# A change to a kernel

A Trainium2 kernel in raw Bass. Each change is traced through the code before it is run; then its result is given, and at the end why.

## The inputs

From the reference program:

~~~python
kernel_name = 'mk_gnn_ffn_d2_gnn_r8_62f190'
~~~

The reference program's inputs, by name, type and shape:

~~~text
x: float32 [6250, 256]
src: int32 [100000]
dst: int32 [100000]
edge_attr_256: float32 [100000, 256]
L0_gnn_W_f: float32 [256, 128]
L0_gnn_a_src_f: float32 [4, 32]
L0_gnn_a_dst_f: float32 [4, 32]
L0_gnn_b_f: float32 [128]
L0_gnn_W_b: float32 [256, 128]
L0_gnn_a_src_b: float32 [4, 32]
L0_gnn_a_dst_b: float32 [4, 32]
L0_gnn_b_b: float32 [128]
L0_gnn_W_fuse: float32 [256, 256]
L0_gnn_b_fuse: float32 [256]
L0_gnn_gamma: float32 [256]
L0_gnn_beta: float32 [256]
L0_gnn_run_mean: float32 [256]
L0_gnn_run_var: float32 [256]
L0_ffn_Wg: float32 [256, 8]
L0_ffn_bg: float32 [8]
L0_ffn_W1: float32 [8, 256, 512]
L0_ffn_b1: float32 [8, 512]
L0_ffn_W2: float32 [8, 512, 256]
L0_ffn_b2: float32 [8, 256]
L1_gnn_Wq: float32 [256, 256]
L1_gnn_bq: float32 [256]
L1_gnn_Wk: float32 [256, 256]
L1_gnn_bk: float32 [256]
L1_gnn_Wv: float32 [256, 256]
L1_gnn_bv: float32 [256]
L1_gnn_We: float32 [256, 256]
L1_gnn_Ws: float32 [256, 256]
L1_gnn_bs: float32 [256]
L1_ffn_W_fx: float32 [256, 512]
L1_ffn_b_fx: float32 [512]
L1_ffn_W_x: float32 [256, 512]
L1_ffn_b_x: float32 [512]
L1_ffn_W_slice: float32 [64, 64]
L1_ffn_b_slice: float32 [64]
L1_ffn_W_q: float32 [64, 64]
L1_ffn_W_k: float32 [64, 64]
L1_ffn_W_v: float32 [64, 64]
L1_ffn_W_out: float32 [512, 256]
L1_ffn_b_out: float32 [256]
L1_ffn_temperature: float32 [1, 8, 1, 1]
~~~

## The kernel

This version passes the check below. Parts that the changes do not touch are left out, as marked.

~~~python
import concourse.bass as bass
from concourse import mybir
from contextlib import ExitStack
FP32 = mybir.dt.float32
BF16 = mybir.dt.bfloat16
I32 = mybir.dt.int32
ALU = mybir.AluOpType
ACT = mybir.ActivationFunctionType
AX = mybir.AxisListType
P = 128
N, D = 6250, 256
E = 100000
NI = -(-N // P)
NG, GT = 7, 7
assert NG * GT == NI
B = 8
T = 784
EP = P * T
NBLK = T // B
LO = 64
KEYS = P * LO
H, C = 8, 32
DEN, MX = H * C, H * C + H
SW = H * C + 2 * H
TW = 136
BIG = 1.0e30
LN_EPS = BN_EPS = 1e-5
EXP = 8
HID = 512
class Chip:
    def semaphores(self, phase, prefix):
        made = []
        def semaphore(name):
            made.append(self.nc.alloc_semaphore(prefix + name))
            return made[-1]
        def clear():
            self.nc.clear_and_free_semaphores(made)
# ... lines 38 to 43 stand in the diff
    return v[lo:lo + n].rearrange("(a n) -> a n", a=1).to_broadcast([P, n])
def layernorm_stats(c, v, w, x_of, n, sqrt_in, sqrt_out, turn):
    for j in range(n):
        c.nc.vector.bn_stats(w["stats"][:, j, :], x_of(j))
    v.drain()
    for j in range(n):
# ... lines 50 to 55 left out
def constants(c):
    nc = c.nc
    with ExitStack() as s:
        made = s.enter_context(nc.semaphore("const_made"))
        got = s.enter_context(nc.semaphore("x_loaded"))
        zero = s.enter_context(nc.semaphore("pad_zeroed"))
        block = s.enter_context(nc.Block())
        @block.gpsimd
        def _(pool):
# ... lines 65 to 68 left out
            nc.gpsimd.affine_select(out=c.ident[:], in_=c.ident[:], compare_op=ALU.not_equal, fill=1.0,
                                    base=0, pattern=[[-1, P]], channel_multiplier=1)
            nc.gpsimd.affine_select(out=c.tri[:], in_=c.tri[:], compare_op=ALU.is_gt, fill=0.0,
                                    base=0, pattern=[[-1, P]], channel_multiplier=1)
            nc.gpsimd.affine_select(out=c.triT[:], in_=c.triT[:], compare_op=ALU.is_gt, fill=0.0,
                                    base=0, pattern=[[1, P]], channel_multiplier=-1)
            nc.gpsimd.iota(c.cols[:], [[1, P]], base=0, channel_multiplier=0,
                           allow_small_or_imprecise_dtypes=True)
            pool.drain()
            nc.gpsimd.memset(c.one[:], 1.0)
            nc.gpsimd.memset(c.zrow[:], 0.0).then_inc(made, 1)
        @block.vector
        def _(v):
            nc.vector.memset(c.x[96:128, :], 0.0).then_inc(zero, 1)
            v.wait_ge(made, 1)
            nc.vector.tensor_copy(c.identb[:], c.ident[:])
            nc.vector.tensor_copy(c.colsb[:], c.cols[:])
            v.drain()
        @block.sync
        def _(sp):
# ... lines 89 to 98 stand in the diff
        sb = lambda n, shape, dt=FP32: s.enter_context(nc.sbuf_tensor(n, shape, dt))
        sem = lambda n: s.enter_context(nc.semaphore(n))
        pb = lambda n: s.enter_context(nc.psum_tensor(n, [P, 512], FP32))
        W = sb("t_W", [P, 2, 2 * TW])
        av = sb("t_av", [P, 4, 4])
        WT = sb("t_WT", [P, 2, 2, P])
# ... lines 105 to 107 left out
        row = sb("t_row", [P, 2, GT, TW])
        psT = [pb("t_psT0"), pb("t_psT1")]
        psO = [pb("t_psO0"), pb("t_psO1")]
        loaded, zeroed, wt, wtc, wa, ready = (sem("t_" + n) for n in ("ld", "z", "wt", "wtc", "wa", "rdy"))
        vin, root, xr, tr, tc, mm, oc, st = (sem("t_" + n) for n in ("vin", "root", "xr", "tr", "tc", "mm", "oc", "st"))
        block = s.enter_context(nc.Block())
        names = [("L0_gnn_a_src_f", 0), ("L0_gnn_a_dst_f", 1), ("L0_gnn_a_src_b", 2), ("L0_gnn_a_dst_b", 3)]
        @block.sync
        def _(sp):
            for d, name in enumerate(("L0_gnn_W_f", "L0_gnn_W_b")):
                sp.dma_start(W[:, :, d * TW:d * TW + P], A[name].rearrange("(k p) c -> p k c", p=P)).then_inc(loaded, 16)
            sp.wait_ge(zeroed, 1)
            for name, at in names:
                for h in range(4):
                    sp.dma_start(av[h * 32:(h + 1) * 32, at, h:h + 1],
                                 A[name][h:h + 1, :].rearrange("a c -> c a")).then_inc(loaded, 16)
            with sp.Fori(0, NG) as g:
                sp.wait_ge(oc, (g + 1) * GT)
                sp.wait_ge(loaded, 16 * 18)
                for d, tab in enumerate((c.t1, c.t2)):
                    sp.dma_start(tab.rearrange("(p i) w -> p (i w)", i=NI)[:, bass.ds(g * (GT * TW), GT * TW)],
                                 row[:, d, :, :]).then_inc(st, 16)
            sp.wait_ge(st, 32 * NG)
        @block.vector
        def _(v):
            nc.vector.memset(av[:], 0.0).then_inc(zeroed, 1)
            with v.Fori(0, NG) as g:
                layernorm_stats(c, v, w, lambda j: c.x[:, bass.ds((g * GT + j) * D, D)], GT, vin, root, g + 1)
                for j in range(GT):
                    nc.vector.tensor_scalar(xln[:, j, :], c.x[:, bass.ds((g * GT + j) * D, D)], w["mv"][:, j, 0:1],
                                            w["rstd"][:, j:j + 1], ALU.subtract, ALU.mult).then_inc(xr, 1)
                v.wait_ge(tr, (g + 1) * GT)
        @block.scalar
        def _(act):
# ... lines 142 to 152 left out
            with act.Fori(0, NG) as g:
                act.wait_ge(vin, g + 1)
                nc.scalar.activation(w["rstd"][:], w["rstd"][:], ACT.Sqrt).then_inc(root, 1)
                for j in range(GT):
                    act.wait_ge(tr, g * GT + j + 1)
                    nc.scalar.activation(xT[:, :, j * P:(j + 1) * P],
                                         psT[j % 2][:, 0:2 * P].rearrange("p (k n) -> p k n", k=2),
                                         ACT.Copy).then_inc(tc, 1)
                for j in range(GT):
                    act.wait_ge(mm, g * GT + j + 1)
                    nc.scalar.activation(row[:, :, j, :], psO[j % 2][:, 0:2 * TW].rearrange("p (d w) -> p d w", d=2),
                                         ACT.Copy).then_inc(oc, 1)
                act.wait_ge(st, (g + 1) * 32)
        @block.tensor
        def _(pe):
# ... lines 168 to 181 left out
            with pe.Fori(0, NG) as g:
                for j in range(GT):
# ... lines 184 to 186 left out
                    for k in range(2):
                        last = nc.tensor.transpose(psT[j % 2][:, k * P:(k + 1) * P], xln[:, j, k * P:(k + 1) * P], c.ident[:])
                    last.then_inc(tr, 1)
                for j in range(GT):
                    pe.wait_ge(tc, g * GT + j + 1)
                    if j >= 2:
                        pe.wait_ge(oc, g * GT + j - 1)
                    for k in range(2):
                        last = nc.tensor.matmul(psO[j % 2][:, 0:2 * TW], xT[:, k, j * P:(j + 1) * P], W[:, k, :],
# ... lines 196 to 407 stand in the diff
        sb = lambda n, shape, dt=FP32: s.enter_context(nc.sbuf_tensor(n, shape, dt))
        sem = c.semaphores(s, "a_")
        startn = sb("a_start", [P, 2, NI], I32)
        logit = sb("a_logit", [P, 2, NI, 4])
        idx = sb("a_idx", [P, 2, GT], I32)
        rows = sb("a_rows", [P, 2, GT, 4])
        val = sb("a_val", [P, 2, T, 4])
        first = sb("a_first", [P, 2, TW])
        ld, rl, sc, fg, vl, chunk = (sem(n) for n in ("ld", "rl", "sc", "fg", "vl", "chunk"))
        block = s.enter_context(nc.Block())
        @block.sync
        def _(sp):
            for d, (tab, rec) in enumerate(((c.t1, c.rec_d), (c.t2, c.rec_s))):
                sp.dma_start(c.rec[:, d, :, :], rec.rearrange("(p t) w -> p t w", p=P)).then_inc(rl, 16)
                sp.dma_start(startn[:, d, :], c.ends[d][0][0:NI * P].rearrange("(p i) -> p i", i=NI)).then_inc(ld, 16)
                sp.dma_start(logit[:, d, :, :], tab.rearrange("(p i) w -> p i w", i=NI)[:, :, 132:136]).then_inc(ld, 16)
            sp.wait_ge(sc, NG * 2 * GT * 16)
            for d, st in enumerate((c.st_f, c.st_b)):
                sp.dma_start(val[:, d, :, :], st[0:EP, :].rearrange("(p t) w -> p t w", p=P)).then_inc(vl, 16)
            sp.wait_ge(vl, 32)
        @block.gpsimd
        def _(pool):
# ... lines 430 to 441 left out
            for d, (tab, col) in enumerate(((c.t1, 0), (c.t2, 1))):
                pool.indirect_dma_start(first[:, d, :], None, tab,
                                        bass.IndirectOffsetOnAxis(ap=c.rec[:, d, 0, col:col + 1], axis=0)).then_inc(fg, 16)
# ... lines 445 to 463 left out
def edge_pass(c, layer):
    nc, A = c.nc, c.A
    U = 2
    B1 = B + 1
    state = c.state[layer]
    with ExitStack() as s:
        sb = lambda n, shape, dt=FP32: s.enter_context(nc.sbuf_tensor(f"e{layer}_{n}", shape, dt))
        sem = c.semaphores(s, f"e{layer}_")
        pb = lambda n: s.enter_context(nc.psum_tensor(f"e{layer}_{n}", [P, 512], FP32))
# ... lines 473 to 475 left out
        else:
            kv, q, ea = sb("kv", [P, U, B, 512]), sb("q", [P, U, B, D]), sb("ea", [P, U, B, D])
# ... lines 478 to 480 left out
            psT = [pb(f"psT{n}") for n in range(4)]
# ... lines 482 to 490 left out
        ld, gat0, gat1, eg0, eg1, used, exd, cwd, dnd, std, act_st, so0, so1, free, dump, tp, tcp, ep, ed = (
            sem(n) for n in ("ld", "gat0", "gat1", "eg0", "eg1", "used", "exd", "cwd", "dnd", "std", "acts", "so0",
                             "so1", "free", "dump", "tp", "tcp", "ep", "ed"))
        gat, eg, so = [gat0, gat1], [eg0, eg1], [so0, so1]
        block = s.enter_context(nc.Block())
        ngat = 2 * B * 16
        @block.sync
        def _(sp):
# ... lines 499 to 504 left out
            with sp.Fori(0, NBLK // U) as i:
                for u in range(U):
                    blk = i * U + u
# ... lines 508 to 515 left out
        def _(pool):
            pool.sem_inc(used, U)
            with pool.Fori(0, NBLK // U) as i:
                for u in range(U):
                    blk = i * U + u
# ... lines 521 to 538 left out
        def _(v):
# ... lines 540 to 549 left out
            with v.Fori(0, NBLK // U) as i:
                for u in range(U):
                    blk = i * U + u
# ... lines 553 to 665 left out
    hd = H // nd
    wd = hd * C
    with ExitStack() as s:
        sb = lambda n, shape, dt=FP32: s.enter_context(nc.sbuf_tensor(f"j{layer}_{n}", shape, dt))
        sem = c.semaphores(s, f"j{layer}_")
        pb = lambda n: s.enter_context(nc.psum_tensor(f"j{layer}_{n}", [P, 512], FP32))
        nxt = sb("nxt", [P, nd], I32)
        last, opened, key, first, before = (sb(n, [P, nd]) for n in ("last", "open", "key", "first", "before"))
        same, pen = sb("same", [P, nd, P]), sb("pen", [P, nd, P])
        junk = sb("junk", [P, nd, P])
# ... lines 676 to 678 left out
        psK = [pb("psK0"), pb("psK1")]
        psM = [pb("psM0"), pb("psM1")]
        psG = [pb("psG0"), pb("psG1")]
        nz, nl, kd, kr, mr, xd, fd, sd, gd = (sem(n) for n in ("nz", "nl", "kd", "kr", "mr", "xd", "fd", "sd", "gd"))
        block = s.enter_context(nc.Block())
        @block.sync
        def _(sp):
            sp.wait_ge(nz, 1)
            for d, rec in enumerate((c.rec_d, c.rec_s)[0:nd]):
                with nc.allow_non_contiguous_dma("one word of each partition's first record"):
                    sp.dma_start(nxt[0:P - 1, d:d + 1],
                                 rec.rearrange("(p t) w -> p t w", t=T)[1:P, 0, d:d + 1]).then_inc(nl, 16)
            sp.wait_ge(nl, 16 * nd)
# ... lines 692 to 744 left out
        def _(act):
            act.wait_ge(xd, 1)
            nc.scalar.activation(fac[:], fac[:], ACT.Exp).then_inc(fd, 1)
# ... lines 748 to 762 left out
    nc, A = c.nc, c.A
    nd = 2 if layer == 0 else 1
    hd = H // nd
# ... lines 766 to 769 left out
        sb = lambda n, shape, dt=FP32: s.enter_context(nc.sbuf_tensor(f"c{layer}_{n}", shape, dt))
        sem = c.semaphores(s, f"c{layer}_")
        pb = lambda n: s.enter_context(nc.psum_tensor(f"c{layer}_{n}", [P, 512], FP32))
# ... lines 773 to 776 left out
        oh = sb("oh", [P, nd, GT, P])
# ... lines 778 to 785 left out
        num, tmp = sb("num", [P, GT, D]), sb("tmp", [P, GT, D])
        psC = [pb("psC0"), pb("psC1")]
        ld, gat, tl, ohd, cm, ccd, xd, fd, used, tr, tc, mm, fs = (sem(n) for n in (
            "ld", "gat", "tl", "ohd", "cm", "ccd", "xd", "fd", "used", "tr", "tc", "mm", "fs"))
# ... lines 790 to 796 left out
        block = s.enter_context(nc.Block())
# ... lines 798 to 987 left out
def experts(c):
    nc, A = c.nc, c.A
    HC = HID // P
    halves = ((0, 4), (4, 3))
    with ExitStack() as s:
        sb = lambda n, shape, dt=FP32: s.enter_context(nc.sbuf_tensor("m_" + n, shape, dt))
        sem = c.semaphores(s, "m_")
        pb = lambda n: s.enter_context(nc.psum_tensor("m_" + n, [P, 512], FP32))
# ... lines 996 to 1001 left out
        gate, rank, mask = sb("gate", [P, GT, EXP]), sb("rank", [P, GT, EXP]), sb("mask", [P, GT, EXP])
# ... lines 1003 to 1006 left out
        psH = [pb(f"psH{n}") for n in range(HC)]
# ... lines 1008 to 1010 left out
        block = s.enter_context(nc.Block())
# ... lines 1012 to 1024 left out
        def _(pool):
            nc.gpsimd.memset(lower[:], 1.0)
            pool.drain()
            nc.gpsimd.affine_select(out=lower[:], in_=lower[:], compare_op=ALU.is_gt, fill=0.0, base=0,
                                    pattern=[[1, EXP], [-1, EXP]], channel_multiplier=0).then_inc(lw, 1)
# ... lines 1030 to 1131 left out
    nc, A = c.nc, c.A
    with ExitStack() as s:
        sb = lambda n, shape, dt=FP32: s.enter_context(nc.sbuf_tensor("q_" + n, shape, dt))
        sem = c.semaphores(s, "q_")
        pb = lambda n: s.enter_context(nc.psum_tensor("q_" + n, [P, 512], FP32))
# ... lines 1137 to 1140 left out
        psT = [pb("psT0"), pb("psT1")]
# ... lines 1142 to 1144 left out
        block = s.enter_context(nc.Block())
        @block.sync
        def _(sp):
            for n, (wn, bn) in enumerate((("Wq", "bq"), ("Wk", "bk"), ("Wv", "bv"), ("Ws", "bs"))):
                sp.dma_start(wall[:, :, n * D:(n + 1) * D], A["L1_gnn_" + wn].rearrange("(k p) n -> p k n", p=P)).then_inc(ld, 16)
                sp.dma_start(ball[:, n * D:(n + 1) * D], row_bcast(A["L1_gnn_" + bn], 0, D)).then_inc(ld, 16)
            with sp.Fori(0, NG) as g:
                sp.wait_ge(rows, g + 1)
                sp.dma_start(c.q.rearrange("(p i) w -> p (i w)", i=NI)[:, bass.ds(g * (GT * D), GT * D)], qrow[:]).then_inc(st, 16)
                sp.dma_start(c.kv.rearrange("(p i) w -> p (i w)", i=NI)[:, bass.ds(g * (2 * GT * D), 2 * GT * D)],
                             kvrow[:]).then_inc(st, 16)
            sp.wait_ge(st, 32 * NG)
# ... lines 1157 to 1176 left out
        def _(act):
            with act.Fori(0, NG) as g:
                root_and_copies(c, act, w, g, vin, root, tr, tc, psT, xT)
# ... lines 1180 to 1198 left out
        block = s.enter_context(nc.Block())
        @block.sync
        def _(sp):
            sp.dma_start(c.rec[:, 0, :, :], c.rec_d.rearrange("(p t) w -> p t w", p=P)).then_inc(rl, 16)
            sp.wait_ge(rl, 16)
        @block.vector
        def _(v):
            v.wait_ge(rl, 16)
            k = c.rec[:, 0, :, 0]
            nc.vector.memset(c.sep[:, 0, 0:1], 0.0)
            nc.vector.tensor_tensor(c.sep[:, 0, 1:T], k[:, 1:T], k[:, 0:T - 1], ALU.is_equal)
            v.drain()
            nc.vector.tensor_scalar(c.sep[:], c.sep[:], 1.0, BIG, ALU.subtract, ALU.mult)
            v.drain()
SH, SG, SC = 8, 64, 64
SQ = SH * SG // P
def slice_attention(c):
    nc, A = c.nc, c.A
    ones = D
    XW = D + 1
    with ExitStack() as s:
        sb = lambda n, shape, dt=FP32: s.enter_context(nc.sbuf_tensor("f_" + n, shape, dt))
        sem = c.semaphores(s, "f_")
# ... lines 1222 to 1266 left out
            def _(act):
                act.wait_ge(t1, 1)
                for q in range(4):
                    last = nc.scalar.activation(wxT[:, 2 * q:2 * q + 2, :, :].rearrange("p a b c -> p (a b c)"),
                                                psA[q][0:SC, :], ACT.Copy)
                last.then_inc(t1c, 1)
# ... lines 1273 to 1293 left out
        with ExitStack() as s2:
# ... lines 1295 to 1298 left out
            pb2 = lambda n: s2.enter_context(nc.psum_tensor("f2_" + n, [P, 512], FP32))
# ... lines 1300 to 1307 left out
            def _(sp):
                with sp.Fori(0, NG) as g:
                    sp.wait_ge(wrc, (g + 1) * GT)
                    sp.dma_start(c.wT[:, bass.ds(g * (SQ * GT * P), SQ * GT * P)], wtT[:]).then_inc(st, 16)
                sp.wait_ge(st, 16 * NG)
            @block.gpsimd
            def _(pool):
                nc.gpsimd.iota(real[:], [[1, NI]], base=0, channel_multiplier=NI,
                               allow_small_or_imprecise_dtypes=True).then_inc(ri, 1)
# ... lines 1317 to 1349 left out
            def _(act):
                with act.Fori(0, NG) as g:
                    root_and_copies(c, act, w, g, vin, root, tr, tc, psT, xT)
                    act.wait_ge(ex, g + 1)
                    nc.scalar.activation(flat(wt[:]), flat(wt[:]), ACT.Exp).then_inc(exd, 1)
                    for j in range(GT):
                        act.wait_ge(wr, g * GT + j + 1)
                        nc.scalar.activation(wtT[:, :, j * P:(j + 1) * P],
                                             psT[j % 2][:, :].rearrange("p (q n) -> p q n", q=SQ), ACT.Copy).then_inc(wrc, 1)
                    act.wait_ge(st, (g + 1) * 16)
# ... lines 1360 to 1389 left out
        with ExitStack() as s3:
# ... lines 1391 to 1407 left out
            def _(sp):
                for half in range(2):
                    sp.dma_start(sh[:].rearrange("g (q b) w -> g q b w", b=2)[:, :, half, :],
                                 sums[half * SG:(half + 1) * SG, :, :]).then_inc(mv, 16)
                sp.wait_ge(mv, 32)
                sp.wait_ge(back, 9)
                for half in range(2):
                    sp.dma_start(ow[half * SG:(half + 1) * SG, :, :],
                                 owh[:].rearrange("g (q b) w -> g q b w", b=2)[:, :, half, :]).then_inc(fin, 16)
                sp.wait_ge(fin, 32)
# ... lines 1418 to 1458 left out
            def _(act):
                act.wait_ge(back, 5)
                nc.scalar.activation(f3(at[:]), f3(at[:]), ACT.Exp).then_inc(mv, 1)
            @block.vector
            def _(v):
# ... lines 1464 to 1488 left out
                tt(at[:], h3(ps[7][0:SG, :]), hsc(mx[:]), ALU.subtract).then_inc(back, 1)
# ... lines 1490 to 1504 left out
        with ExitStack() as s4:
            wtT = s4.enter_context(nc.sbuf_tensor("f4_wtT", [P, 2, SQ, GT * P], FP32))
            psO = [s4.enter_context(nc.psum_tensor(f"f4_psO{n}", [P, 512], FP32)) for n in range(GT)]
            lw0, lw1, mmd, od, so = (sem("4" + n) for n in ("lw0", "lw1", "mm", "od", "so"))
            lw = [lw0, lw1]
            block = s4.enter_context(nc.Block())
            @block.sync
            def _(sp):
                for g in range(NG):
                    if g >= 2:
                        sp.wait_ge(mmd, g - 1)
# ... lines 1516 to 1524 stand in the diff
                    pe.wait_ge(lw[g % 2], 16 * (g // 2 + 1))
                    if g:
                        pe.wait_ge(od, g)
                    for j in range(GT):
                        for q in range(SQ):
                            last = nc.tensor.matmul(psO[j][:, 0:D], wtT[:, g % 2, q, j * P:(j + 1) * P], ow[:, q, :],
# ... lines 1531 to 1544 left out
def build(nc, A, out):
    c = Chip()
    c.nc, c.A, c.out = nc, A, out
    dram = lambda n, shape, dt=FP32: nc.dram_tensor(n, shape, dt).ap()
    c.t1, c.t2 = dram("t1", (NI * P, TW)), dram("t2", (NI * P, TW))
    c.rec_d, c.rec_s = dram("rec_d", (EP, 4), I32), dram("rec_s", (EP, 4), I32)
# ... lines 1551 to 1556 stand in the diff
        sb = lambda n, shape, dt=FP32: s.enter_context(nc.sbuf_tensor(n, shape, dt))
        c.x = sb("x", [P, NI * D])
        c.ident, c.tri, c.triT, c.cols = (sb(n, [P, P]) for n in ("ident", "tri", "triT", "cols"))
        c.identb, c.colsb = sb("identb", [P, P], BF16), sb("colsb", [P, P], BF16)
# ... lines 1561 to 1566 stand in the diff
        sort_edges(c)
        edges = s.enter_context(ExitStack())
        se = lambda n, shape, dt=FP32: edges.enter_context(nc.sbuf_tensor(n, shape, dt))
        c.rec, c.sep, c.ar = se("rec", [P, 2, T, 4], I32), se("sep", [P, 2, T]), se("ar", [P, T, 8])
        targets_logits(c)
# ... lines 1572 to 1579 left out
        c.rec, c.sep = se("rec1", [P, 1, T, 4], I32), se("sep1", [P, 1, T])
# ... lines 1581 to 1611 left out
~~~

## The check

Each version is built for the chip and then run in the instruction-level simulator with its race detector on. The run must end, and the outputs must be finite and agree with the reference within bounds. A version can fail by a data race, a semaphore race, a deadlock, NaN or inf, wrong values, a read of memory that it has not written, or a refusal by the build. The simulator fills memory that was never written with NaN and refuses most reads of bytes that still belong to an earlier tile. The race detector takes semaphore waits and drains, with what follows from them, as order. Queue order serves between TensorE's matmuls and transposes, except in the row-tile case below; on another engine it does not order a compute instruction's write after an earlier compute instruction's read, whatever the distance. It also counts as data races, when nothing orders them, two engines on one PSUM bank and 32-partition quadrant, reads included; two matmuls from different row tiles of one tiling mode into one bank and quadrant; and two Pool instructions in which different Q7 cores both read or both write the same 16 partitions, the cores being counted from each operand's start partition. A wait on an engine's compute instruction covers its earlier compute instructions. Most reads of SBUF or PSUM bytes last written under another tensor's name are refused, padding included.

## Change 1, to the kernel above

~~~diff
--- before.py
+++ after.py
@@ -38,6 +38,8 @@
             self.nc.all_engine_barrier()
         phase.callback(clear)
         return semaphore
+    def flag_on(self, eng):
+        return eng.value_load(self.flag[0:1, 0:1], min_val=0, max_val=EP)
     def alone(self, eng):
         eng.sem_inc(self.placed, 1)
 def row_bcast(v, lo, n):
@@ -89,10 +91,11 @@
             x = c.A["x"]
             full = (P - 1) * NI
             sp.wait_ge(zero, 1)
-            sp.dma_start(c.x[0:P - 1, :], x[0:full, :].rearrange("(p i) d -> p (i d)", i=NI)).then_inc(got, 16)
+            for p0, p1 in slices_of(0, P - 1):
+                sp.dma_start(c.x[p0:p1, :], x[p0 * NI:p1 * NI, :].rearrange("(p i) d -> p (i d)", i=NI)).then_inc(got, 16)
             sp.dma_start(c.x[P - 1:P, 0:(N - full) * D],
                          x[full:N, :].rearrange("(p i) d -> p (i d)", p=1)).then_inc(got, 16)
-            sp.wait_ge(got, 32)
+            sp.wait_ge(got, 48)
 def layer0_tables(c):
     nc, A = c.nc, c.A
     with ExitStack() as s:
@@ -196,212 +199,268 @@
                                                 start=(k == 0), stop=(k == 1))
                     last.then_inc(mm, 1)
                 pe.wait_ge(oc, (g + 1) * GT)
+def slices_of(p0, p1):
+    return [(p0, 112), (112, p1)]
 def sort_edges(c):
     nc, A = c.nc, c.A
     U = 2
     with ExitStack() as s:
         sb = lambda n, shape, dt=FP32: s.enter_context(nc.sbuf_tensor(n, shape, dt))
-        sem = c.semaphores(s, "s_")
-        pb = lambda n, shape=(P, 512), dt=FP32: s.enter_context(nc.psum_tensor(n, list(shape), dt))
         key = sb("s_key", [P, 2, T], I32)
-        dig = sb("s_dig", [P, 2, 2, T], I32)
-        eid = sb("s_eid", [P, T], I32)
+        dig = sb("s_dig", [P, 2, 2, T + B], I32)
+        rec = sb("s_rec", [P, T, 4], I32)
         oh = sb("s_oh", [P, U, 2, B, P], BF16)
         ol = sb("s_ol", [P, U, 2, B, LO], BF16)
-        keyf = sb("s_kf", [P, U, 2, B])
-        oht = sb("s_oht", [P, 4, P])
-        tab = sb("s_tab", [P, 4, LO])
-        junk = sb("s_junk", [P, P])
-        junk1, junk2 = sb("s_junk1", [P, 2 * B, P], BF16), sb("s_junk2", [P, 2 * B, LO], BF16)
-        rank = sb("s_rank", [P, U, 2, 2, B])
-        posf = sb("s_posf", [P, 2, B])
-        pos = sb("s_pos", [P, U, 2, B], I32)
-        rec = sb("s_rec", [P, U, B, 4], I32)
-        hist, base, tmp = sb("s_hist", [P, 2, LO]), sb("s_base", [P, 2, LO]), sb("s_tmp", [P, LO])
-        tot, offs = sb("s_tot", [P, 2]), sb("s_offs", [P, 2])
-        nid = sb("s_nid", [P, LO])
-        ends = sb("s_ends", [P, 2, 2, LO], I32)
-        psT = [pb(f"s_psT{k}", (P, 1024), BF16) for k in range(2)]
-        psK = [pb(f"s_psK{k}") for k in range(2)]
-        psH = [pb(f"s_psH{k}") for k in range(2)]
-        psR = [pb(f"s_psR{k}") for k in range(2)]
-        kz, kld, made1, used1, hd, hc, off, offc, bd = (sem(n) for n in ("kz", "kld", "m1", "u1", "hd", "hc", "off", "offc", "bd"))
-        made2, tp, tpc, kr, eqd, tbc, lk, lkd, hu, pd, sct0, sct1, rz, wr = (sem(n) for n in (
-            "m2", "tp", "tpc", "kr", "eqd", "tbc", "lk", "lkd", "hu", "pd", "sct0", "sct1", "rz", "wr"))
-        sct = [sct0, sct1]
-        recs_free, ids = sem("recs_free"), sem("ids")
-        block = s.enter_context(nc.Block())
+        base = sb("s_base", [P, 2, LO])
         full = (P - 1) * T
-        def one_hots(v, t0, u):
-            for k in range(2):
-                nc.vector.tensor_tensor(oh[:, u, k, :, :], c.colsb[:, :].unsqueeze(1).to_broadcast([P, B, P]),
-                                        dig[:, k, 0, bass.ds(t0, B)].unsqueeze(2).to_broadcast([P, B, P]), ALU.is_equal)
-                last = nc.vector.tensor_tensor(ol[:, u, k, :, :], c.colsb[:, 0:LO].unsqueeze(1).to_broadcast([P, B, LO]),
-                                               dig[:, k, 1, bass.ds(t0, B)].unsqueeze(2).to_broadcast([P, B, LO]), ALU.is_equal)
-            return last
-        @block.sync
-        def _(sp):
-            sp.wait_ge(kz, 1)
-            for k, name in enumerate(("dst", "src")):
-                a = A[name]
-                sp.dma_start(key[0:P - 1, k, :], a[0:full].rearrange("(p t) -> p t", t=T)).then_inc(kld, 16)
-                sp.dma_start(key[P - 1:P, k, 0:E - full], a[full:E].rearrange("(p t) -> p t", p=1)).then_inc(kld, 16)
-            for a in (c.st_f, c.st_b):
-                sp.dma_start(a[0:EP, :].rearrange("(p t) w -> p (t w)", p=P), c.zrow[:]).then_inc(rz, 16)
-            sp.wait_ge(rz, 32)
-            sp.wait_ge(bd, 1)
-            for k in range(2):
-                for q in range(2):
-                    sp.dma_start(c.ends[k][q].rearrange("(p l) -> p l", l=LO), ends[:, k, q, :]).then_inc(wr, 16)
-            sp.wait_ge(wr, 64)
-            sp.sem_inc(recs_free, U)
-            with sp.Fori(0, NBLK // U) as i:
-                for u in range(U):
-                    sp.wait_ge(sct[u], (i + 1) * (16 * 2 * B))
-                    sp.sem_inc(recs_free, 1)
-        @block.vector
-        def _(v):
-            nc.vector.memset(key[:], N).then_inc(kz, 1)
-            v.wait_ge(kld, 64)
-            nc.vector.tensor_scalar(dig[:, :, 0, :], key[:], 6, None, ALU.logical_shift_right)
-            nc.vector.tensor_scalar(dig[:, :, 1, :], key[:], LO - 1, None, ALU.bitwise_and)
-            v.drain()
-            v.sem_inc(used1, U)
-            with v.Fori(0, NBLK // U) as i:
-                for u in range(U):
-                    v.wait_ge(used1, i * U + u + 1)
-                    one_hots(v, (i * U + u) * B, u).then_inc(made1, 1)
-            v.wait_ge(ids, 1)
-            v.wait_ge(hd, 1)
-            for k in range(2):
-                nc.vector.tensor_copy(hist[:, k, :], psH[k][:, 0:LO])
-            v.drain()
-            for k in range(2):
-                nc.vector.tensor_reduce(tot[:, k:k + 1], hist[:, k, :], AX.X, ALU.add)
-            v.drain()
-            nc.vector.tensor_copy(junk[:, 0:2], tot[:]).then_inc(hc, 1)
-            v.wait_ge(off, 1)
-            nc.vector.tensor_copy(offs[:], psR[0][:, 0:2])
-            v.drain()
-            nc.vector.memset(tmp[:], 0.0)
-            v.drain()
-            for k in range(2):
-                nc.vector.tensor_tensor_scan(base[:, k, :], hist[:, k, :], tmp[:], offs[:, k:k + 1], ALU.add, ALU.add)
-            v.drain()
-            for k in range(2):
-                nc.vector.tensor_scalar(tmp[:], hist[:, k, :], 0.5, None, ALU.is_ge)
-                nc.vector.tensor_scalar(junk[:, 0:LO], base[:, k, :], -1.0 - EP, None, ALU.add)
-                nc.vector.tensor_tensor(base[:, k, :], base[:, k, :], hist[:, k, :], ALU.subtract)
-                v.drain()
-                nc.vector.tensor_tensor(junk[:, 0:LO], junk[:, 0:LO], tmp[:], ALU.mult)
-                nc.vector.tensor_tensor(junk[:, LO:2 * LO], base[:, k, :], nid[:], ALU.subtract)
-                v.drain()
-                nc.vector.tensor_scalar(ends[:, k, 1, :], junk[:, 0:LO], float(EP), None, ALU.add)
-                nc.vector.tensor_tensor(junk[:, LO:2 * LO], junk[:, LO:2 * LO], tmp[:], ALU.mult)
-                v.drain()
-                nc.vector.tensor_tensor(ends[:, k, 0, :], junk[:, LO:2 * LO], nid[:], ALU.add)
-                v.drain()
-            nc.vector.tensor_copy(tmp[:], base[:, 0, :]).then_inc(bd, 1)
-            with v.Fori(0, NBLK // U) as i:
-                for u in range(U):
-                    blk = i * U + u
-                    v.wait_ge(hu, (blk + 1) * 2 * B)
-                    nc.vector.tensor_copy(keyf[:, u, :, :], key[:, :, bass.ds(blk * B, B)])
-                    one_hots(v, blk * B, u).then_inc(made2, 1)
-                    v.drain()
-                    for j in range(B):
+        def one_hots(t0, u, k):
+            nc.vector.tensor_tensor(oh[:, u, k, :, :], c.colsb[:, :].unsqueeze(1).to_broadcast([P, B, P]),
+                                    dig[:, k, 0, bass.ds(t0, B)].unsqueeze(2).to_broadcast([P, B, P]), ALU.is_equal)
+            return nc.vector.tensor_tensor(ol[:, u, k, :, :], c.colsb[:, 0:LO].unsqueeze(1).to_broadcast([P, B, LO]),
+                                           dig[:, k, 1, bass.ds(t0, B)].unsqueeze(2).to_broadcast([P, B, LO]), ALU.is_equal)
+        with ExitStack() as s1:
+            sb1 = lambda n, shape, dt=FP32: s1.enter_context(nc.sbuf_tensor(n, shape, dt))
+            sem = c.semaphores(s1, "h_")
+            pb = lambda n: s1.enter_context(nc.psum_tensor(n, [P, 512], FP32))
+            nxt = sb1("h_nxt", [P, 1], I32)
+            down = sb1("h_down", [P, T])
+            viol = sb1("h_viol", [P, 2])
+            hist, tmp = sb1("h_hist", [P, 2, LO]), sb1("h_tmp", [P, LO])
+            junk, tot, offs = sb1("h_junk", [P, P]), sb1("h_tot", [P, 2]), sb1("h_offs", [P, 2])
+            nid = sb1("h_nid", [P, LO])
+            ends = sb1("h_ends", [P, 2, 2, LO], I32)
+            psH = [pb("h_psH0"), pb("h_psH1")]
+            psR, psV = pb("h_psR"), pb("h_psV")
+            kz, kld, made, used, hd, hc, off, bd, rz, wr, ids, rd, rw, vs, vd = (sem(n) for n in (
+                "kz", "kld", "made", "used", "hd", "hc", "off", "bd", "rz", "wr", "ids", "rd", "rw", "vs", "vd"))
+            block = s1.enter_context(nc.Block())
+            @block.sync
+            def _(sp):
+                sp.wait_ge(kz, 1)
+                for k, name in enumerate(("dst", "src")):
+                    a = A[name]
+                    for p0, p1 in slices_of(0, P - 1):
+                        sp.dma_start(key[p0:p1, k, :], a[p0 * T:p1 * T].rearrange("(p t) -> p t", t=T)).then_inc(kld, 16)
+                    sp.dma_start(key[P - 1:P, k, 0:E - full], a[full:E].rearrange("(p t) -> p t", p=1)).then_inc(kld, 16)
+                with nc.allow_non_contiguous_dma("one word per partition"):
+                    sp.dma_start(nxt[0:P - 1, :], A["dst"][T - 0:T + (P - 2) * T + 1:T].rearrange("(p a) -> p a", a=1)).then_inc(kld, 16)
+                ea = A["edge_attr_256"]
+                sp.dma_start(c.ea_tail[0:E - 112 * T, :].rearrange("(a n) w -> a (n w)", a=16),
+                             ea[112 * T:E, :].rearrange("(a n) w -> a (n w)", a=16)).then_inc(rz, 16)
+                sp.dma_start(c.ea_tail[E - 112 * T:16 * T, :].rearrange("(a n) w -> a (n w)", a=16),
+                             ea[0:EP - E, :].rearrange("(a n) w -> a (n w)", a=16)).then_inc(rz, 16)
+                for a in (c.st_f, c.st_b):
+                    sp.dma_start(a[0:EP, :].rearrange("(p t) w -> p (t w)", p=P), c.zrow[:]).then_inc(rz, 16)
+                sp.wait_ge(rd, 1)
+                sp.dma_start(c.rec_d.rearrange("(p t) w -> p t w", p=P), rec[:]).then_inc(rw, 16)
+                sp.wait_ge(bd, 1)
+                for k in range(2):
+                    for q in range(2):
+                        sp.dma_start(c.ends[k][q].rearrange("(p l) -> p l", l=LO), ends[:, k, q, :]).then_inc(wr, 16)
+                sp.wait_ge(wr, 64)
+                sp.wait_ge(rw, 16)
+                sp.wait_ge(rz, 64)
+            @block.vector
+            def _(v):
+                nc.vector.memset(key[:], N)
+                nc.vector.memset(nxt[:], N).then_inc(kz, 1)
+                nc.vector.memset(dig[:, :, :, T:T + B], 0)
+                v.wait_ge(kld, 112)
+                nc.vector.tensor_scalar(dig[:, :, 0, 0:T], key[:], 6, None, ALU.logical_shift_right)
+                nc.vector.tensor_scalar(dig[:, :, 1, 0:T], key[:], LO - 1, None, ALU.bitwise_and)
+                v.drain()
+                v.sem_inc(used, U)
+                with v.Fori(0, NBLK // U) as i:
+                    for u in range(U):
+                        v.wait_ge(used, i * U + u + 1)
+                        one_hots((i * U + u) * B, u, 0)
+                        one_hots((i * U + u) * B, u, 1).then_inc(made, 1)
+                nc.vector.tensor_tensor(down[:, 1:T], key[:, 0, 1:T], key[:, 0, 0:T - 1], ALU.is_lt)
+                nc.vector.tensor_tensor(down[:, 0:1], nxt[:], key[:, 0, T - 1:T], ALU.is_lt)
+                v.drain()
+                nc.vector.tensor_reduce(viol[:, 0:1], down[:], AX.X, ALU.add)
+                v.wait_ge(ids, 1)
+                nc.vector.tensor_copy(rec[:, :, 0:2], key[:].rearrange("p k t -> p t k")).then_inc(rd, 1)
+                v.drain()
+                nc.vector.tensor_copy(viol[:, 1:2], viol[:, 0:1]).then_inc(vs, 1)
+                v.wait_ge(hd, 1)
+                for k in range(2):
+                    nc.vector.tensor_copy(hist[:, k, :], psH[k][:, 0:LO])
+                nc.vector.tensor_copy(c.flag[:], psV[:, 0:1])
+                v.drain()
+                for k in range(2):
+                    nc.vector.tensor_reduce(tot[:, k:k + 1], hist[:, k, :], AX.X, ALU.add)
+                v.drain()
+                nc.vector.tensor_copy(junk[:, 0:2], tot[:]).then_inc(hc, 1)
+                v.wait_ge(off, 1)
+                nc.vector.tensor_copy(offs[:], psR[:, 0:2])
+                nc.vector.memset(tmp[:], 0.0)
+                v.drain()
+                for k in range(2):
+                    nc.vector.tensor_tensor_scan(base[:, k, :], hist[:, k, :], tmp[:], offs[:, k:k + 1], ALU.add, ALU.add)
+                v.drain()
+                for k in range(2):
+                    nc.vector.tensor_scalar(tmp[:], hist[:, k, :], 0.5, None, ALU.is_ge)
+                    nc.vector.tensor_scalar(junk[:, 0:LO], base[:, k, :], -1.0 - EP, None, ALU.add)
+                    v.drain()
+                    nc.vector.tensor_tensor(base[:, k, :], base[:, k, :], hist[:, k, :], ALU.subtract)
+                    nc.vector.tensor_tensor(junk[:, 0:LO], junk[:, 0:LO], tmp[:], ALU.mult)
+                    v.drain()
+                    nc.vector.tensor_tensor(junk[:, LO:2 * LO], base[:, k, :], nid[:], ALU.subtract)
+                    nc.vector.tensor_scalar(ends[:, k, 1, :], junk[:, 0:LO], float(EP), None, ALU.add)
+                    v.drain()
+                    nc.vector.tensor_tensor(junk[:, LO:2 * LO], junk[:, LO:2 * LO], tmp[:], ALU.mult)
+                    v.drain()
+                    nc.vector.tensor_tensor(ends[:, k, 0, :], junk[:, LO:2 * LO], nid[:], ALU.add)
+                    v.drain()
+                nc.vector.tensor_copy(tmp[:], base[:, 0, :]).then_inc(bd, 1)
+            @block.tensor
+            def _(pe):
+                for k in range(2):
+                    nc.tensor.matmul(psH[k][:, 0:LO], c.zrow[:, 0:P], c.zrow[:, 0:LO], start=True, stop=False)
+                with pe.Fori(0, NBLK // U) as i:
+                    for u in range(U):
+                        pe.wait_ge(made, i * U + u + 1)
                         for k in range(2):
-                            n = 2 * j + k
-                            v.wait_ge(kr, blk * 2 * B + n + 1)
-                            nc.vector.scalar_tensor_tensor(out=junk1[:, n, :], in0=psK[k][:, 0:P], scalar=keyf[:, u, k, j:j + 1],
-                                                           in1=c.tri[:], op0=ALU.is_equal, op1=ALU.mult,
-                                                           accum_out=rank[:, u, k, 0, j:j + 1]).then_inc(eqd, 1)
-                            v.wait_ge(lk, blk * 2 * B + n + 1)
-                            nc.vector.scalar_tensor_tensor(out=junk2[:, n, :], in0=psR[k][:, 0:LO], scalar=1.0,
-                                                           in1=ol[:, u, k, j, :], op0=ALU.mult, op1=ALU.mult,
-                                                           accum_out=rank[:, u, k, 1, j:j + 1]).then_inc(lkd, 1)
-                    v.drain()
-                    nc.vector.tensor_tensor(posf[:], rank[:, u, :, 0, :], rank[:, u, :, 1, :], ALU.add)
-                    v.drain()
-                    v.wait_ge(recs_free, blk + 1)
-                    nc.vector.tensor_copy(pos[:, u, :, :], posf[:])
-                    nc.vector.tensor_copy(rec[:, u, :, 0:2], key[:, :, bass.ds(blk * B, B)].rearrange("p k t -> p t k"))
-                    nc.vector.tensor_copy(rec[:, u, :, 2], eid[:, bass.ds(blk * B, B)]).then_inc(pd, 1)
-        @block.scalar
-        def _(act):
-            act.wait_ge(bd, 1)
-            with act.Fori(0, NBLK // U) as i:
-                for u in range(U):
-                    blk = i * U + u
-                    for j in range(B):
-                        for k in range(2):
-                            n = 2 * j + k
-                            r = n % 4
-                            act.wait_ge(tp, blk * 2 * B + n + 1)
-                            nc.scalar.activation(oht[:, r, :], psT[k][:, 0:P], ACT.Copy).then_inc(tpc, 1)
-                            act.wait_ge(hu, (blk + U) * 2 * B + n - 1)
-                            nc.scalar.activation(tab[:, r, :], psH[k][:, 0:LO], ACT.Copy).then_inc(tbc, 1)
-        @block.tensor
-        def _(pe):
-            for k in range(2):
-                nc.tensor.matmul(psH[k][:, 0:LO], c.zrow[:, 0:P], c.zrow[:, 0:LO], start=True, stop=False)
-            with pe.Fori(0, NBLK // U) as i:
-                for u in range(U):
-                    pe.wait_ge(made1, i * U + u + 1)
-                    for k in range(2):
-                        for j in range(B):
-                            last = nc.tensor.matmul(psH[k][:, 0:LO], oh[:, u, k, j, :], ol[:, u, k, j, :], start=False, stop=False)
-                    last.then_inc(used1, 1)
-            for k in range(2):
-                last = nc.tensor.matmul(psH[k][:, 0:LO], c.zrow[:, 0:P], c.zrow[:, 0:LO], start=False, stop=True)
-            last.then_inc(hd, 1)
-            pe.wait_ge(hc, 1)
-            nc.tensor.matmul(psR[0][:, 0:2], c.triT[:], tot[:], start=True, stop=True).then_inc(off, 1)
-            pe.wait_ge(bd, 1)
-            for k in range(2):
-                last = nc.tensor.matmul(psH[k][:, 0:LO], c.ident[:], base[:, k, :], start=True, stop=True)
-            last.then_inc(hu, 2 * U * B)
-            pe.sem_inc(eqd, 2)
-            pe.sem_inc(lkd, 2)
-            pe.sem_inc(tpc, 2)
-            with pe.Fori(0, NBLK // U) as i:
-                for u in range(U):
-                    blk = i * U + u
-                    pe.wait_ge(made2, blk + 1)
-                    for j in range(B):
-                        for k in range(2):
-                            n = 2 * j + k
-                            r = n % 4
-                            pe.wait_ge(tpc, blk * 2 * B + n + 1)
-                            nc.tensor.transpose(psT[k][:, 0:P], oh[:, u, k, j, :], c.identb[:]).then_inc(tp, 1)
-                            pe.wait_ge(eqd, blk * 2 * B + n + 1)
-                            nc.tensor.matmul(psK[k][:, 0:P], keyf[:, u, k, j:j + 1].to_broadcast([P, P]), c.ident[:],
-                                             start=True, stop=True).then_inc(kr, 1)
-                            pe.wait_ge(tbc, blk * 2 * B + n + 1)
-                            pe.wait_ge(lkd, blk * 2 * B + n + 1)
-                            nc.tensor.matmul(psR[k][:, 0:LO], oht[:, r, :], tab[:, r, :], start=True, stop=True).then_inc(lk, 1)
-                            last = nc.tensor.matmul(psH[k][:, 0:LO], oh[:, u, k, j, :], ol[:, u, k, j, :],
-                                                    start=False, stop=True, skip_group_check=True)
-                            last.then_inc(hu, 1)
-        @block.gpsimd
-        def _(pool):
-            nc.gpsimd.iota(eid[:], [[1, T]], base=0, channel_multiplier=T)
-            nc.gpsimd.iota(nid[:], [[1, LO]], base=EP, channel_multiplier=LO, allow_small_or_imprecise_dtypes=True)
-            nc.gpsimd.memset(rec[:], 0)
-            pool.drain()
-            nc.gpsimd.tensor_scalar(eid[:], eid[:], E - 1, None, ALU.min).then_inc(ids, 1)
-            pool.drain()
-            pool.wait_ge(kz, 1)
-            with pool.Fori(0, NBLK // U) as i:
-                for u in range(U):
-                    pool.wait_ge(pd, i * U + u + 1)
-                    c.alone(pool)
-                    for j in range(B):
-                        for k, a in enumerate((c.rec_d, c.rec_s)):
-                            pool.indirect_dma_start(a, bass.IndirectOffsetOnAxis(ap=pos[:, u, k, j:j + 1], axis=0),
-                                                    rec[:, u, j, :], None).then_inc(sct[u], 16)
-            for u in range(U):
-                pool.wait_ge(sct[u], 16 * 2 * B * (NBLK // U))
+                            for j in range(B):
+                                last = nc.tensor.matmul(psH[k][:, 0:LO], oh[:, u, k, j, :], ol[:, u, k, j, :],
+                                                        start=False, stop=False)
+                        last.then_inc(used, 1)
+                pe.wait_ge(vs, 1)
+                nc.tensor.matmul(psV[:, 0:1], c.one[:, 0:1].to_broadcast([P, P]), viol[:, 1:2], start=True, stop=True)
+                for k in range(2):
+                    last = nc.tensor.matmul(psH[k][:, 0:LO], c.zrow[:, 0:P], c.zrow[:, 0:LO], start=False, stop=True)
+                last.then_inc(hd, 1)
+                pe.wait_ge(hc, 1)
+                nc.tensor.matmul(psR[:, 0:2], c.triT[:], tot[:], start=True, stop=True).then_inc(off, 1)
+            @block.gpsimd
+            def _(pool):
+                nc.gpsimd.iota(rec[:, :, 2], [[1, T]], base=0, channel_multiplier=T)
+                nc.gpsimd.iota(nid[:], [[1, LO]], base=EP, channel_multiplier=LO, allow_small_or_imprecise_dtypes=True)
+                nc.gpsimd.memset(rec[:, :, 3], 0)
+                pool.drain()
+                nc.gpsimd.tensor_scalar(rec[:, :, 2], rec[:, :, 2], E - 1, None, ALU.min).then_inc(ids, 1)
+        def rank_pass(k, rec_out, only_if_unsorted):
+            with ExitStack() as s2:
+                sb2 = lambda n, shape, dt=FP32: s2.enter_context(nc.sbuf_tensor(f"s{k}_{n}", shape, dt))
+                sem = c.semaphores(s2, f"s{k}_")
+                pb = lambda n, shape=(P, 512), dt=FP32: s2.enter_context(nc.psum_tensor(f"s{k}_{n}", list(shape), dt))
+                keyf = sb2("kf", [P, U, B])
+                oht = sb2("oht", [P, U, B, P])
+                tab = sb2("tab", [P, B, LO])
+                junk = sb2("junk", [P, B, P], BF16)
+                hit = sb2("hit", [P, B, LO])
+                rank = sb2("rank", [P, 2, B])
+                pos = sb2("pos", [P, U, B], I32)
+                row = sb2("row", [P, U, B, 4], I32)
+                psT = [pb(f"psT{u}", (P, 1024), BF16) for u in range(U)]
+                psK = [pb(f"psK{q}") for q in range(2)]
+                psR = [pb(f"psR{u}") for u in range(U)]
+                psH = pb("psH")
+                made, tp, tpc, kr, eqd, tbc, lk, lkd, hu, pd, sct0, sct1, rows_free = (sem(n) for n in (
+                    "made", "tp", "tpc", "kr", "eqd", "tbc", "lk", "lkd", "hu", "pd", "sct0", "sct1", "rows_free"))
+                sct = [sct0, sct1]
+                block = s2.enter_context(nc.Block())
+                def when(eng):
+                    if not only_if_unsorted:
+                        return ExitStack()
+                    return eng.If(c.flag_on(eng) > 0)
+                @block.sync
+                def _(sp):
+                    with when(sp):
+                        sp.sem_inc(rows_free, U)
+                        with sp.Fori(0, NBLK // U) as i:
+                            for u in range(U):
+                                sp.wait_ge(sct[u], (i + 1) * (16 * B))
+                                sp.sem_inc(rows_free, 1)
+                @block.vector
+                def _(v):
+                    with when(v):
+                        nc.vector.tensor_copy(keyf[:, 0, :], key[:, k, 0:B])
+                        one_hots(0, 0, k).then_inc(made, 1)
+                        with v.Fori(0, NBLK // U) as i:
+                            for u in range(U):
+                                blk = i * U + u
+                                v.wait_ge(hu, (blk + 1) * B)
+                                nc.vector.tensor_copy(keyf[:, 1 - u, :], dig[:, k, 0, bass.ds((blk + 1) * B, B)])
+                                v.drain()
+                                nc.vector.scalar_tensor_tensor(out=keyf[:, 1 - u, :], in0=keyf[:, 1 - u, :], scalar=float(LO),
+                                                               in1=dig[:, k, 1, bass.ds((blk + 1) * B, B)],
+                                                               op0=ALU.mult, op1=ALU.add)
+                                one_hots((blk + 1) * B, 1 - u, k).then_inc(made, 1)
+                                for j in range(B):
+                                    if j % 4 == 0:
+                                        v.wait_ge(kr, blk * 2 + j // 4 + 1)
+                                    last = nc.vector.scalar_tensor_tensor(
+                                        out=junk[:, j, :], in0=psK[j // 4][:, (j % 4) * P:(j % 4 + 1) * P],
+                                        scalar=keyf[:, u, j:j + 1], in1=c.tri[:], op0=ALU.is_equal, op1=ALU.mult,
+                                        accum_out=rank[:, 0, j:j + 1])
+                                    if j % 4 == 3:
+                                        last.then_inc(eqd, 1)
+                                v.wait_ge(lk, blk + 1)
+                                nc.vector.tensor_tensor(hit[:], psR[u][:, :].rearrange("p (j l) -> p j l", l=LO),
+                                                        ol[:, u, k, :, :], ALU.mult).then_inc(lkd, 1)
+                                v.drain()
+                                nc.vector.tensor_reduce(rank[:, 1, :], hit[:], AX.X, ALU.add)
+                                v.drain()
+                                v.wait_ge(rows_free, blk + 1)
+                                nc.vector.tensor_tensor(pos[:, u, :], rank[:, 0, :], rank[:, 1, :], ALU.add)
+                                nc.vector.tensor_copy(row[:, u, :, :], rec[:, bass.ds(blk * B, B), :]).then_inc(pd, 1)
+                @block.scalar
+                def _(act):
+                    with when(act):
+                        with act.Fori(0, NBLK // U) as i:
+                            for u in range(U):
+                                blk = i * U + u
+                                act.wait_ge(tp, blk + 1)
+                                nc.scalar.activation(oht[:, u, :, :].rearrange("p j n -> p (j n)"), psT[u][:, :],
+                                                     ACT.Copy).then_inc(tpc, 1)
+                                for j in range(B):
+                                    act.wait_ge(hu, (blk + U) * B + j)
+                                    nc.scalar.activation(tab[:, j, :], psH[:, 0:LO], ACT.Copy).then_inc(tbc, 1)
+                @block.tensor
+                def _(pe):
+                    with when(pe):
+                        nc.tensor.matmul(psH[:, 0:LO], c.ident[:], base[:, k, :], start=True, stop=True).then_inc(hu, U * B)
+                        pe.sem_inc(eqd, 2)
+                        pe.sem_inc(lkd, U)
+                        with pe.Fori(0, NBLK // U) as i:
+                            for u in range(U):
+                                blk = i * U + u
+                                pe.wait_ge(made, blk + 1)
+                                for j in range(B):
+                                    last = nc.tensor.transpose(psT[u][:, j * P:(j + 1) * P], oh[:, u, k, j, :], c.identb[:])
+                                last.then_inc(tp, 1)
+                                for q in range(2):
+                                    pe.wait_ge(eqd, blk * 2 + q + 1)
+                                    for j in range(4 * q, 4 * q + 4):
+                                        last = nc.tensor.matmul(psK[q][:, (j % 4) * P:(j % 4 + 1) * P],
+                                                                keyf[:, u, j:j + 1].to_broadcast([P, P]), c.ident[:],
+                                                                start=True, stop=True)
+                                    last.then_inc(kr, 1)
+                                pe.wait_ge(lkd, blk + 1)
+                                for j in range(B):
+                                    pe.wait_ge(tbc, blk * B + j + 1)
+                                    last = nc.tensor.matmul(psR[u][:, j * LO:(j + 1) * LO], oht[:, u, j, :], tab[:, j, :],
+                                                            start=True, stop=True)
+                                    if j == B - 1:
+                                        last.then_inc(lk, 1)
+                                    nc.tensor.matmul(psH[:, 0:LO], oh[:, u, k, j, :], ol[:, u, k, j, :],
+                                                     start=False, stop=True, skip_group_check=True).then_inc(hu, 1)
+                @block.gpsimd
+                def _(pool):
+                    with when(pool):
+                        with pool.Fori(0, NBLK // U) as i:
+                            for u in range(U):
+                                pool.wait_ge(pd, i * U + u + 1)
+                                c.alone(pool)
+                                for j in range(B):
+                                    pool.indirect_dma_start(rec_out, bass.IndirectOffsetOnAxis(ap=pos[:, u, j:j + 1], axis=0),
+                                                            row[:, u, j, :], None).then_inc(sct[u], 16)
+                        for u in range(U):
+                            pool.wait_ge(sct[u], 16 * B * (NBLK // U))
+        rank_pass(1, c.rec_s, False)
+        rank_pass(0, c.rec_d, True)
 def targets_logits(c):
     nc = c.nc
     with ExitStack() as s:
@@ -1516,9 +1575,10 @@
                     sp.dma_start(wtT[:, g % 2, :, :], c.wT[:, g * SQ * GT * P:(g + 1) * SQ * GT * P]).then_inc(lw[g % 2], 16)
                 sp.wait_ge(od, NG)
                 full = (P - 1) * NI
-                sp.dma_start(c.out[0:full, :].rearrange("(p i) d -> p (i d)", i=NI), c.x[0:P - 1, :]).then_inc(so, 16)
+                for p0, p1 in slices_of(0, P - 1):
+                    sp.dma_start(c.out[p0 * NI:p1 * NI, :].rearrange("(p i) d -> p (i d)", i=NI), c.x[p0:p1, :]).then_inc(so, 16)
                 sp.dma_start(c.out[full:N, :].rearrange("(p i) d -> p (i d)", p=1), c.x[P - 1:P, 0:(N - full) * D]).then_inc(so, 16)
-                sp.wait_ge(so, 32)
+                sp.wait_ge(so, 48)
             @block.tensor
             def _(pe):
                 for g in range(NG):
@@ -1551,6 +1611,7 @@
     c.ends = [[dram(f"{w}_{k}", (KEYS,), I32) for w in ("start", "end")] for k in ("d", "s")]
     c.st_f, c.st_b = dram("st_f", (EP + KEYS, 4)), dram("st_b", (EP + KEYS, 4))
     c.state = [dram("state0", (EP + 1, SW)), dram("state1", (EP + 1, SW))]
+    c.ea_tail = dram("ea_tail", (16 * T, D))
     c.wT = dram("wT", (P, SQ * NI * P))
     c.kv, c.q = dram("kv", (NI * P, 512)), dram("q", (NI * P, D))
     with ExitStack() as s:
@@ -1561,6 +1622,7 @@
         c.zrow, c.one = sb("zrow", [P, T * 4]), sb("one", [P, 1])
         c.tail = sb("tail", [P, SW])
         c.carry, c.fkey = sb("carry", [P, 2 * 137]), sb("fkey", [P, 2])
+        c.flag = sb("flag", [P, 1], I32)
         c.placed = s.enter_context(nc.semaphore("placed"))
         constants(c)
         layer0_tables(c)
~~~

### Trace

1. The hunks, in order.
- `flag_on`: an engine loads `c.flag[0:1, 0:1]` into a register.
- `constants`: the x load becomes two slices plus the tail, with `got` 32 to 48.
- `sort_edges`: one block becomes a histogram phase (`h_`: `nxt`, `down`, `viol`, `psH`, `psR`, `psV`) and `rank_pass` for k=1 (always) and k=0 (only if `c.flag` > 0). `dig` grows by B columns, `rec` holds all T records, and vector builds one block ahead.
- `slice_attention`: the store is sliced, `so` 32 to 48.
- `build`: `c.ea_tail` and `c.flag` are added.

2. Sliced DMAs. `slices_of(0, 127)` gives (0,112) and (112,127). With the tail that is three DMAs, so 48 for `got` and for `so`. Row ranges `p0*NI:p1*NI` match 49 rows per partition. For `kld`, each key takes 3 DMAs, so 6, plus `nxt`, 7 × 16 = 112, as waited.

3. Does the strided `nxt` source stay in bounds? It starts at 784 and ends at 784 + 126·784 = 99568, below 100000, which is 127 elements into `nxt[0:127]`. Partition 127 keeps N from the memset, ordered by `kz`. The key memset precedes it on the same engine and the wait covers it.

4. `ea_tail`: E − 112·784 = 12192 rows, 12192/16 = 762. The rest is 12544 − 12192 = 352 = EP − E, and 352/16 = 22. Four DMAs raise `rz` to 64, as waited.

5. Histogram phase. `used` starts at 2, and PE adds one per block after both k. Vector at block 2 waits for 3, met by block 0's last matmul, which is the last reader of slot 0. The slots are safe here.
`rec[:, :, 2]` and `[:, :, 3]` come from Pool, and vector writes columns 0:2 after `ids`. The DMA waits for `rd`, which follows vector's wait on `ids`. `viol[:, 1:2]` is written after a drain and PE waits `vs`. `c.flag` reads `psV` after `hd`, and PE's `psV` matmul precedes the one carrying `hd`. PE then writes only `psR`, after `hc`.

6. The base/ends chain. In each k, `tmp` and `junk[:, 0:LO]` are written, then a drain. `base -= hist` and `junk *= tmp` follow, then another drain. `junk[:, LO:]` is made, drained, masked, drained, and copied to `ends`, drained. The k=1 rewrite of `tmp` follows those drains. The chain closes.

7. `rank_pass` PSUM: `psT` 2 banks of 1024 bf16, `psK` 2, `psR` 2, `psH` 1, so 7 of 8. PE has no wait on `tpc`. Can `psT[u]` or `oht[u]` race? ACT copies `psT[u]` before its `tab` copies, and PE waits `tbc >= blk * B + j + 1`. That wait covers ACT's earlier copy, so both the `oht` read and the later overwrite of `psT[u]` are ordered.

8. `psH` and `tab`. The seed matmul raises `hu` by 16. ACT waits `(blk + U) * B + j`: block 0, j=0 needs 16, and j=3 needs 19. PE adds column j only after `tbc`. `tab[:, 0]` is rewritten in block 1 after `hu >= 24`, so all block 0's reads of it are complete.

9. `psK`/`psR`. `eqd` starts at 2. Block 1, q=0 waits for 3, vector's increment after block 0's j=3. `lkd` starts at 2, and block 2 waits for 3, vector's read of `psR[0]` in block 0. `kr` is 2·blk+1 at j=0 and 2·blk+2 at j=4. All agree. Matmuls with `start=True` share columns of one bank but do not accumulate; the Trainium skill's PSUM page says that clearing drops status bits and not data.

10. The look-ahead. In block `blk` vector executes `v.wait_ge(hu, (blk + 1) * B)` and then writes `keyf[:, 1 - u, :]` and `one_hots((blk + 1) * B, 1 - u, k)`. Slot 1−u last held block blk−1. Which reads of it remain open?
PE reads `oh[:, u, k, j, :]` in the transposes and, with `ol`, in the `psH` matmul of each j, the one that increments `hu`. Block blk−1's adds are finished when `hu` is 16 + 8·blk. The wait asks only 8·blk + 8. In the removed code the same shape of threshold guarded slot u of block blk, whose former holder was blk−2; the new code writes a block earlier.

11. By hand. Block 0: wait `hu >= 8`, met by the seed's 16, writes slot 1, never used before. Block 1 (u=1): wait `hu >= 16`, also met by the seed alone, then writes slot 0, which PE read in block 0. Does another wait close it?
Vector waited `lk >= 1` at the end of block 0. That increment is on the `psR` matmul at j=7: `if j == B - 1: last.then_inc(lk, 1)`. The next PE instruction is `nc.tensor.matmul(psH[:, 0:LO], oh[:, u, k, j, :], ol[:, u, k, j, :], ...)` for j=7, after the increment, so `lk` covers only j=0..6. `rows_free` at block 0 is met by SP's initial 2, and SP's later increments come from the scatters, which follow `pd` from vector. `kr` of block 1 would cover it, but vector waits on that after `one_hots`. Vector drains order only vector. So the j=7 read of `oh[:, 0, 1, 7, :]` and `ol[:, 0, 1, 7, :]` has no order with vector's write of slot 0.

12. Middle and last trips. Block 49 waits for 400, while block 48's last add brings `hu` to 16 + 49·8 = 408. Block 97 waits for 784, while block 96's last add gives 792. The gap is one block every time. `keyf[1-u]` itself is safe, its `psK` readers preceding `lk`.

13. Remaining places. The last look-ahead reads `dig` columns 784:792, written by `nc.vector.memset(dig[:, :, :, T:T + B], 0)`. `pos` and `row` wait on `rows_free`, fed from `sct` after 16·8 per block. `c.flag` is written in an earlier block than the `If` that reads it. How the builder takes `value_load` on every engine is not shown; nothing printed makes it illegal.

14. Weighing. The only fault found is the missing order between PE's j=7 `psH` matmul and vector's overwrite of that slot's one-hots. It sits in `rank_pass(1, c.rec_s, False)`, which always runs, and first appears at block 1. In time the matmul probably ends well before the write, so values would likely be right, but no wait or drain states the order. The forecast is a data race in SBUF.

Verdict before the run: it fails with a data race (chance of passing: 6 in 100).

### Result

The version failed with a data race.

~~~text
RaceCondition: Single-core race (core 0)
WRITE(s_oh) without proper synchronization with prior op READ(s_oh) which is PE instruction #1815, but this WRITE is only synchronized with PE instructions through #1814.
Prior Instruction I-972 :  PE Matmult out=[dt.float32@s1_psH_set:[[512, 128], [1, 64]]] in=[dt.bfloat16@s_ol_set+960:[[2048, 128], [1, 64]], dt.bfloat16@s_oh_set+1920:[[4096, 128], [1, 128]]] start_tensor_calc=False stop_tensor_calc=True tile_size=(128, 128) tile_position=(0, 0)  update:S[s1_hu]++1
Current Instruction I-772 : DVE TensorTensor out=[dt.bfloat16@s_oh_set+1024:[[4096, 128], [1, 1024]]] in=[dt.bfloat16@colsb_set:[[128, 128], [0, 8], [1, 128]], dt.int32@s_dig_set:R[DVE_tmp_762][[3168, 128], [1, 8], [0, 128]]] op=AluOpType.is_equal 
~~~

## Trying a fix

Steps 10 and 11 found it: PE #1815 is block 0's j=7 `psH` matmul, reading `s_oh+1920`. The DVE write at `+1024` is block 1's look-ahead, ordered only through #1814, the `lk` matmul. The wait must count all block blk−1's adds, 16 + 8·blk.

~~~diff
--- before.py
+++ after.py
@@ -382,5 +382,5 @@
                             for u in range(U):
                                 blk = i * U + u
-                                v.wait_ge(hu, (blk + 1) * B)
+                                v.wait_ge(hu, (blk + U) * B)
                                 nc.vector.tensor_copy(keyf[:, 1 - u, :], dig[:, k, 0, bass.ds((blk + 1) * B, B)])
                                 v.drain()
~~~

Block 0 still passes on the seed's 16; block 1 waits for 24, which is block 0's last add, so both one-hot tensors are free before slot 0 is rewritten. No cycle arises: the adds of block blk−1 need only vector work from earlier blocks, and PE's next block already has its `made`. Block 97 waits for 792, which block 96 reaches. The main remaining risk is a later fault in the conditional second pass or in left-out code. Chance of passing: 82 in 100.

The patched version passed the check.

The run confirms that the raised wait orders the pair and ends without deadlock; the patched version was not run on a chip. The patch cures the fault with the least count that does: 16 + 8·blk is block blk−1's last add, PE's last read of the slot's one-hots. The `keyf` writes, which were already safe, stand behind the same wait and are now held to that add as well; the one-block look-ahead stays. The printed code shows no second place to mend.

## Why change 1 failed

The deciding rule is the check's: a wait on an engine's compute instruction covers it and its earlier compute instructions, not later ones. In the removed code vector built slot u, last held by blk−2. Its seed raised `hu` by 32 and each block by 16, so `(blk + 1) * 2 * B` was exactly that block's last add.

On a chip harm is unclear: nothing orders the pair, but several vector instructions lie between `lk` and the write, so the matmul has likely finished (not run).

The trace in hindsight. Steps 10 and 11 decided it, and both hold on the pair that raced. The counts of step 12, the DMA totals of steps 2 to 4 and the counts of steps 8 and 9 agree with the code when recounted. One phrase is false: step 11 says slot 1 was "never used before", but the histogram phase filled and read both slots of `s_oh`; vector's wait on `hd` covers those PE reads, so block 0's write is still ordered. Step 13 left open how the builder takes `value_load` on every engine; the patched version, which passed with only the wait changed, settles that for the check. Step 14's remark that values would likely be right is a guess on timing, not run.

To carry over. When a producer is moved one block ahead into a double-buffered slot, recompute its wait from the slot's new former holder, seed included, and check that the awaited increment sits on or after the reading engine's last read of that slot, unless another wait already orders that read before the write.
